# A change to a kernel

A Trainium2 kernel in raw Bass. Each change is traced through the code before it is run; then its result is given, and at the end why.

## The inputs

From the reference program:

~~~python
kernel_name = 'mk_decoder_postln_d2_seqx_r8_4c479e'
~~~

The reference program's inputs, by name, type and shape:

~~~text
x: float32 [16, 128, 256]
ctx_2048: float32 [16, 128, 256]
L0_attn_Wq: float32 [256, 256]
L0_attn_bq: float32 [256]
L0_attn_Wk: float32 [256, 256]
L0_attn_bk: float32 [256]
L0_attn_Wv: float32 [256, 256]
L0_attn_bv: float32 [256]
L0_attn_Wo: float32 [256, 256]
L0_attn_bo: float32 [256]
L0_xattn_gamma: float32 []
L0_ffn_w_gate: float32 [1024, 256]
L0_ffn_w_up: float32 [1024, 256]
L0_ffn_w_down: float32 [256, 1024]
L1_attn_q_a_w: float32 [256, 192]
L1_attn_q_a_ln_w: float32 [192]
L1_attn_q_b_w: float32 [192, 3072]
L1_attn_kv_a_w: float32 [256, 1088]
L1_attn_kv_a_ln_w: float32 [64]
L1_attn_kv_b_w: float32 [64, 4096]
L1_attn_o_w: float32 [2048, 256]
L1_ffn_router_w: float32 [8, 256]
L1_ffn_shared_gate: float32 [176, 256]
L1_ffn_shared_up: float32 [176, 256]
L1_ffn_shared_down: float32 [256, 176]
L1_ffn_w_gate: float32 [8, 176, 256]
L1_ffn_w_up: float32 [8, 176, 256]
L1_ffn_w_down: float32 [8, 256, 176]
~~~

## The kernel

This version passes the check below. Parts that the changes do not touch are left out, as marked.

~~~python
from collections import namedtuple
from contextlib import ExitStack
import numpy as np
from concourse import mybir
F32 = mybir.dt.float32
BF16 = mybir.dt.bfloat16
I32 = mybir.dt.int32
FP8 = mybir.dt.float8e4
ALU = mybir.AluOpType
ACT = mybir.ActivationFunctionType
AX = mybir.AxisListType
B, S, D = 16, 128, 256
# ... lines 13 to 64 left out
        self.one = sb("one", [128, 1], F32)
# ... lines 66 to 128 left out
def cross_attention(nc, sh, named, begun, tiles, x_in, q_parts, x_out, ctx_t_in, older, gamma_in=None):
    H, SCALE = 8, float(HD) ** -0.5
    wait = wait_from(begun)
# ... lines 132 to 134 left out
    NM, NR, MP, PT, OT, RD, RN = tiles.NM, tiles.NR, tiles.MP, tiles.PT, tiles.OT, tiles.RD, tiles.RN
# ... lines 136 to 217 left out
    def tensor(pe):
        def scores(n):
            b, h = n // H, n % H
            if h == 0:
                wait(pe, stack_loaded[b % 4], 32 * len(RUNS) * (b // 4 + 1))
            wait(pe, max_done, n - 2)
            for qc in range(2):
                last = pe.matmul(p_s[n % 3][:, qc, :], QS[b % 4][0:STACK, h, 128 * qc:128 * qc + 128],
                                 KS[b % 4][0:STACK, h, :], start=True, stop=True)
            last.then_inc(scores_ready, 1)
# ... lines 228 to 242 left out
        def weigh(b, g):
# ... lines 244 to 247 left out
            elif b == 0:
# ... lines 249 to 275 left out
        for n in range(LEAD):
            if n == 2 and first:
                pe.wait_ge(older["x_free"], B + len(WEIGHTS_AT))
            elif n == 2:
                pe.wait_ge(older["q_act"], 2 * B)
                pe.wait_ge(older["q_dve"], 2 * B)
            scores(n)
# ... lines 283 to 293 left out
        def slot(n):
# ... lines 295 to 298 left out
            if n + LEAD < H * B:
                scores(n + LEAD)
# ... lines 301 to 316 left out
    def vector(dve):
        def maxima(n):
            b, h = n // H, n % H
            wait(dve, scores_ready, n + 1)
            if h % 4 == 0:
                wait(dve, part_steps, 4 * (n // 4 - 3))
            dve.tensor_reduce(NM[b % 2][:, h, :], p_s[n % 3][:, :, :], AX.X, ALU.max,
                              negate=True).then_inc(max_done, 1)
        def divide(b):
# ... lines 326 to 359 left out
        for n in range(LEAD):
            maxima(n)
            yield "score", n
        def slot(n):
            b, h = n // H, n % H
            if n + LEAD < H * B:
                maxima(n + LEAD)
            if h == 4 and b >= 1:
                divide(b - 1)
# ... lines 369 to 373 left out
        divide(B - 1)
# ... lines 375 to 438 left out
    def scalar(act):
# ... lines 440 to 445 left out
        def exps(n):
            g, j = n // 4 % 2, n % 4
            wait(act, shifted_ready, n + 1)
            if j == 0:
                wait(act, pv_done, n // 4 - 1)
            act.activation(PT[g][:, j, :, :], p_e[n % 2][:, :, :], ACT.Exp,
                           scale=SCALE).then_inc(exp_done, 1)
# ... lines 453 to 458 left out
        def slot(n):
            b, h = n // H, n % H
            exps(n)
# ... lines 462 to 522 left out
def self_attention(nc, sh, named, banks, x_in, x_t_in, ctx_in, weights_in, biases_in, bv_in, w_out_in, b_out_in, mx_in, absorb_in,
# ... lines 524 to 526 left out
    with ExitStack() as ctx:
# ... lines 528 to 567 left out
        PT = [sb(f"pt{u}", [128, 4, 128], F32) for u in range(2)]
# ... lines 569 to 571 left out
        AT = sb("at", [128, KC, S], F32)
# ... lines 573 to 718 left out
        def tensor(pe):
# ... lines 720 to 770 left out
            def scores(b, g):
                n = G * b + g
                if g == 0:
                    pe.wait_ge(stack_loaded[b % 3], STACK_LOADS * (b // 3 + 1))
                wait(pe, max_done, n - 1)
                pe.matmul(p_s[g % 2][:, :, :], sh.identb[:, :], sh.mask_qk[:, :, :], start=True, stop=False,
                          skip_group_check=True)
                for j, (h, c) in enumerate(heads(g)):
                    last = pe.matmul(p_s[g % 2][:, j, :], QS[b % 3][:, h, tok(c)], KS[b % 3][:, h, tok(c)],
                                     start=False, stop=(j == 3), skip_group_check=True)
                last.then_inc(scores_ready, 1)
# ... lines 782 to 835 left out
            for g in range(G):
                scores(0, g)
            pe.wait_ge(const_ready, 7)
            turn_max(0, 0)
            def step(b):
                for g in range(G):
# ... lines 842 to 846 left out
                    if later(b):
                        scores(b + 1, g)
# ... lines 849 to 875 left out
        def vector(dve):
# ... lines 877 to 890 left out
            def quantize(t, steps):
                n, k = t // 4, t % 4
                for s in steps:
                    wait(dve, quant_steps, WEIGHT_STEPS * t + s)
                    if s == 0 and k == 0:
                        dve.wait_ge(raw_loaded[n], 16 if n == 0 else 32)
                    if s == 8:
                        wait(dve, mx_scaled, t)
                    weight_step(dve, s, raw[n][:, HALF * k:HALF * (k + 1)], scratch,
                                UP_SCALE if n == 1 else 1.0).then_inc(quant_steps, 1)
            def maxima(b, g):
                dve.wait_ge(scores_ready, G * b + g + 1)
                if g % 2 == 0 and b >= 2:
                    dve.wait_ge(part_steps, 4 * (2 * (b - 2) + g // 2) + 4)
                dve.tensor_reduce(NM[b % 2][:, 4 * g:4 * g + 4], p_s[g % 2][:, :, :], AX.X, ALU.max,
                                  negate=True).then_inc(max_done, 1)
            def divide(b):
# ... lines 908 to 946 left out
            for g in range(G):
                maxima(0, g)
            def step(b):
                chunk = 1 <= b <= 12
                for g in range(G):
                    if later(b):
                        maxima(b + 1, g)
                    if g == 0 and b >= 2:
                        normalise(b - 2)
                    if g == 1 and b:
                        divide(b - 1)
# ... lines 958 to 965 left out
                    if chunk:
                        quantize(b - 1, ((0, 1, 2), (3, 4, 5), (6, 7), (8, 9, 10))[g])
# ... lines 968 to 972 left out
            divide(B - 1)
# ... lines 974 to 1061 left out
        def scalar(act):
# ... lines 1063 to 1156 left out
            def exps(b, g):
                n = G * b + g
                act.wait_ge(shifted_ready, n + 1)
                wait(act, pv_done, n - 1)
                act.activation(PT[g % 2][:, :, :], p_e[g % 2][:, :, :], ACT.Exp, scale=SCALE).then_inc(exp_done, 1)
# ... lines 1162 to 1184 left out
            def step(b):
                if b:
                    copy_out(b - 1)
                for g in range(G):
                    exps(b, g)
# ... lines 1190 to 1303 left out
def mx_latent_attention(nc, sh, named, tiles, banks, older, x_in, x_out, q_out, experts_in, q_a_in, kv_a_latent_in, kv_a_rope_in):
    G, SCALE = 4, float(NOPE + ROPE) ** -0.5
    QKL = Q_LORA + LATENT
    with ExitStack() as ctx:
# ... lines 1308 to 1340 left out
        PT = [sb(f"la_pt{u}", [128, 4, 128], F32) for u in range(2)]
# ... lines 1342 to 1362 left out
        x_scaled, inner_scaled = sem("x_scaled"), sem("inner_scaled")
# ... lines 1364 to 1432 left out
        def tensor(pe):
            def turn_x(m):
                pe.wait_ge(x_scaled, m + 1)
                wait(pe, mx_ln_steps, 1 if m == 1 else 3 * (m - 2) + 1)
                for c in range(KC):
                    last = pe.transpose(p_x[:, c, :], QX[:, 128 * c:128 * c + 128], sh.identb[:, :])
                last.then_inc(mx_turned, 1)
            def gates(m):
                pe.wait_ge(mx_copied, m + 1)
                wait(pe, inner_copied, 1 if m == 1 else m - 1)
                for f in range(2):
                    for c in range(KC):
                        last = pe.matmul(p_m[f][:, :], QXT[:, c, :], sh.w_gate[:, c, HALF * f:HALF * (f + 1)],
                                         start=(c == 0), stop=(c == KC - 1))
                    last.then_inc(gates_ready, 1)
            def ups(m):
                for f in range(2):
                    pe.wait_ge(gated, 2 * m + f + 1)
                    for c in range(KC):
                        last = pe.matmul(p_m[f][:, :], QXT[:, c, :], sh.w_up[:, c, HALF * f:HALF * (f + 1)],
                                         start=(c == 0), stop=(c == KC - 1))
                    last.then_inc(ups_ready, 1)
            def turn_inner(m):
                pe.wait_ge(inner_scaled, m + 1)
                if m == 0:
                    pe.wait_ge(inner_done, 1)
                elif real(m + 1):
                    pe.wait_ge(inner_done, 2 * (m + 1) + 1)
                else:
                    pe.wait_ge(inner_copied, m)
                for k in range(8):
                    last = pe.transpose(p_i[:, k, :], QI[:, 128 * k:128 * k + 128], sh.identb[:, :])
                last.then_inc(inner_turned, 1)
            def down(m):
                pe.wait_ge(inner_copied, m + 1)
                if m == 0:
                    pe.wait_ge(inner_done, 2)
                elif real(m + 1):
                    pe.wait_ge(inner_done, 2 * (m + 1) + 2)
                else:
                    pe.wait_ge(mx_ln_steps, 3 * (m - 1) + 1)
                for k in range(8):
                    last = pe.matmul(p_d, QIT[:, k, :], sh.w_down[:, k, :], start=(k == 0), stop=(k == 7))
                last.then_inc(down_ready, 1)
            def f0(b):
                pe.wait_ge(xm_done, b + 1)
                wait(pe, q_dve, 2 * b)
                for c in range(KC):
                    last = pe.transpose(p_f[0][:, 128 * c:128 * c + 128], XM[b % 3][:, 128 * c:128 * c + 128], sh.ident[:, :])
                last.then_inc(x_turned, 1)
            def f1(b):
                pe.wait_ge(x_copied, b + 1)
                if b == 0:
                    pe.wait_ge(weights_loaded, 48)
                wait(pe, ln_steps, 3 * (b - 2) + 1)
                for c in range(KC):
                    last = pe.matmul(p_f[1][:, 0:QKL], XT[:, c, :], WA[:, c, :], start=(c == 0), stop=(c == KC - 1))
                last.then_inc(qa_ready, 1)
            def rope(b, n):
                if n == 0:
                    pe.wait_ge(x_copied, b + 1)
                else:
                    pe.wait_ge(qa_normed, 2 * b + 2)
                for k in range(4):
                    pair_at = 128 * (4 * n + k)
                    for c in range(KC):
                        last = pe.matmul(p_f[n][:, 128 * k:128 * k + 128], WR[:, c, pair_at:pair_at + 128],
                                         XT[:, c, :], start=(c == 0), stop=(c == KC - 1))
                last.then_inc(rope_ready, 1)
            def f4(b):
                pe.wait_ge(qa_normed, 2 * b + 2)
                pe.wait_ge(rope_act, b + 1)
                pe.transpose(p_f[0][:, 0:128], QN[:, 0:128], sh.ident[:, :])
                pe.transpose(p_f[0][:, 128:256], QN[:, 128:256], sh.ident[:, :])
                pe.transpose(p_f[0][:, 256:384], LL[b % 2][:, 0:128], sh.ident[:, :]).then_inc(qn_turned, 1)
            def queries(b, n):
# ... lines 1509 to 1512 left out
                    pe.wait_ge(q_act, 2 * b + 1)
                    pe.wait_ge(q_dve, 2 * b + 1)
                for odd in range(2):
                    for j in range(4):
                        pe.matmul(p_f[1 - odd][:, 128 * j:128 * j + 128], sh.q_w[:, 0, 8 * n + 4 * odd + j, :], QT[:, 0, :],
                                  start=(j == 0), stop=False, skip_group_check=True)
                for j in range(4):
                    for odd in range(2):
                        rows = slice(64 * odd, 64 * odd + 64)
                        last = pe.matmul(p_f[1 - odd][:, 128 * j:128 * j + 128], sh.q_w[rows, 1, 8 * n + 4 * odd + j, :],
                                         QT[rows, 1, :], start=False, stop=(j == 3), skip_group_check=True)
                last.then_inc(q_ready, 1)
            def project(b):
                pe.wait_ge(heads_act, 2 * b + 2)
                pe.wait_ge(heads_dve, 2 * b + 2)
                pe.wait_ge(q_act, 2 * min(b + 2, B))
                for k in range(8):
                    last = pe.matmul(p_f[1][:, 0:D], HT[:, k, :], sh.vo_w[:, k, :], start=(k == 0), stop=(k == 7))
                last.then_inc(ret_ready, 1)
            def scores(b, g):
                n = G * b + g
                if g == 0:
                    pe.wait_ge(latent_placed, 2 * b + 2)
                    pe.wait_ge(rope_act, b + 1)
                if g == 2:
                    pe.wait_ge(rope_dve, b + 1)
                if g % 2:
                    pe.wait_ge(q_dve, 2 * b + g // 2 + 1)
                else:
                    pe.wait_ge(q_act, 2 * b + g // 2 + 1)
                if n < 2:
                    pe.matmul(p_s[g % 2][:, :, :], sh.identb[:, :], sh.mask_qk[:, :, :], start=True, stop=False,
                              skip_group_check=True)
                else:
                    pe.wait_ge(mask_set, n - 1)
                for j in range(4):
                    last = pe.matmul(p_s[g % 2][:, j, :], QQ[b % 2][:, 4 * g + j, :], KK[b % 2][:, 4 * g + j, :],
                                     start=False, stop=(j == 3), skip_group_check=True)
                last.then_inc(scores_ready, 1)
            def turn_exps(b, g):
                n = G * b + g
                pe.wait_ge(normed, n + 1)
                wait(pe, p_copied, n)
                for j in range(4):
                    last = pe.transpose(p_t[:, j, :], PQ[g % 2][:, j, :], sh.ident[:, :])
                last.then_inc(p_turned, 1)
            def weigh(b, g):
                n = G * b + g
                pe.wait_ge(p_copied, n + 1)
                if g % 2:
                    pe.wait_ge(heads_act, 2 * b + g // 2 + 1)
                else:
                    wait(pe, heads_dve, 2 * b + g // 2)
                exps = PT[g % 2][:, :, :].rearrange("p (k o) s -> p k o s", o=2)
                for odd in range(2):
                    rows = slice(LATENT * odd, LATENT * (odd + 1))
                    last = pe.matmul(p_o[rows, :, :], LL[b % 2][:, rows], exps[:, :, odd, :], start=True, stop=True)
                last.then_inc(pv_done, 1)
            def step(c):
                now, later, inner, gate = real(c), real(c + 1), c > -2 and real(c + 2), real(c + 3)
                if c == -2:
                    turn_inner(0)
                    yield c, "turned"
                    down(0)
# ... lines 1577 to 1582 stand in the diff
                    turn_x(c + 3)
                if now:
                    scores(c, 2)
                    turn_exps(c, 1)
                    weigh(c, 0)
                if later:
                    f1(c + 1)
                if gate:
                    gates(c + 3)
                if now:
                    scores(c, 3)
                    weigh(c, 1)
                yield c, 0
                if later:
                    rope(c + 1, 0)
                if now:
                    turn_exps(c, 2)
                if gate:
                    ups(c + 3)
                if later:
                    rope(c + 1, 1)
                yield c, 1
                if now:
                    weigh(c, 2)
                yield c, 2
                if later:
                    f4(c + 1)
                if inner:
                    turn_inner(c + 2)
                if now:
                    turn_exps(c, 3)
                yield c, 3
                if later:
                    queries(c + 1, 0)
                if now:
                    weigh(c, 3)
                yield c, 4
                if inner:
                    down(c + 2)
                if later:
                    scores(c + 1, 0)
                    queries(c + 1, 1)
                    scores(c + 1, 1)
                if now:
                    project(c)
                if later:
                    turn_exps(c + 1, 0)
            pe.wait_ge(older["max_done"], 8 * B)
            for c in range(-AHEAD, B):
                yield c
                yield from step(c)
        def scalar(act):
            def copy_x(m):
                act.wait_ge(mx_turned, m + 1)
                wait(act, ups_ready, 2 * m)
                act.activation(QXT[:, :, :], p_x, ACT.Copy).then_inc(mx_copied, 1)
            def tanh_gates(m):
                for f in range(2):
                    act.wait_ge(gates_ready, 2 * m + f + 1)
                    wait(act, inner_done, 2 * (m - 1) + f + 1)
                    act.activation(SG[f][:, :], p_m[f][:, :], ACT.Tanh, scale=0.5).then_inc(tanh_done, 1)
            def copy_inner(m):
                act.wait_ge(inner_turned, m + 1)
                wait(act, down_ready, m)
                act.activation(QIT[:, :, :], p_i, ACT.Copy).then_inc(inner_copied, 1)
            def f0(b):
                act.wait_ge(x_turned, b + 1)
                wait(act, rope_ready, 2 * b)
                act.activation(XT[:, :, :], p_f[0][:, 0:256].rearrange("p (c s) -> p c s", c=KC), ACT.Copy).then_inc(x_copied, 1)
            def f1(b):
                act.wait_ge(qa_ready, b + 1)
                wait(act, squares, 2 * b)
                wait(act, rms_steps, 2 * (b - 1) + 1)
                for n, part in enumerate((slice(0, Q_LORA), slice(Q_LORA, QKL))):
                    act.activation(SQ[:, part], p_f[1][:, part], ACT.Square, scale=float(part.stop - part.start) ** -0.5,
                                   accum_out=SS[:, n:n + 1]).then_inc(squares, 1)
            def rope0(b):
                act.wait_ge(rope_ready, 2 * b + 1)
                wait(act, scores_ready, G * (b - 2) + 2)
                for odd in range(2):
                    rows = slice(64 * odd, 64 * odd + 64)
                    to = KK[b % 2][rows, 0:8, :].rearrange("p (k o) s -> p k o s", o=2)[:, :, odd, :]
                    last = act.activation(to, p_f[0][rows, :].rearrange("p (k s) -> p k s", k=4), ACT.Copy)
                last.then_inc(rope_act, 1)
            def f4(b):
                act.wait_ge(qn_turned, b + 1)
                wait(act, q_ready, 2 * b)
                wait(act, latent_placed, 2 * b)
                act.activation(QT[:, :, :], p_f[0][:, 0:256].rearrange("p (c s) -> p c s", c=2), ACT.Copy)
                act.activation(LT[:, :], p_f[0][:, 256:384], ACT.Copy).then_inc(qn_copied, 1)
            def queries(b, g):
                act.wait_ge(q_ready, 2 * b + g // 2 + 1)
                wait(act, scores_ready, G * (b - 2) + g + 1)
                act.activation(QQ[b % 2][:, 4 * g:4 * g + 4, :], p_f[(5 + g) % 2][:, :].rearrange("p (j s) -> p j s", j=4),
                               ACT.Copy).then_inc(q_act, 1)
            def heads(b, g):
                n = G * b + g
                act.wait_ge(pv_done, n + 1)
                if g == 0:
                    wait(act, ret_ready, b)
                act.activation(HT[:, 2 * g:2 * g + 2, :], p_o[:, :, :], ACT.Copy).then_inc(heads_act, 1)
            def exps(b, g):
                n = G * b + g
                act.wait_ge(max_done, n + 1)
                wait(act, p_turned, n - 1)
                for j in range(4):
                    last = act.activation(PQ[g % 2][:, j, :], p_s[g % 2][:, j, :], ACT.Exp,
                                          bias=NM[b % 2][:, 4 * g + j:4 * g + j + 1],
                                          accum_out=SM[g % 2][:, j:j + 1])
                last.then_inc(exp_done, 1)
            def set_mask(b, g):
                n = G * b + g
                if 2 <= n < G * B:
                    wait(act, exp_done, n - 1)
                    act.activation(p_s[g % 2][:, :, :], sh.mask_qk[:, :, :], ACT.Copy).then_inc(mask_set, 1)
            def step(c):
# ... lines 1699 to 1704 stand in the diff
                    copy_x(c + 3)
                if now:
                    exps(c, 2)
                    heads(c, 0)
                if later:
                    f1(c + 1)
                if gate:
                    tanh_gates(c + 3)
                if now:
                    exps(c, 3)
                if later:
                    rope0(c + 1)
                if now:
                    heads(c, 2)
                if later:
                    f4(c + 1)
                if inner:
                    copy_inner(c + 2)
                if later:
                    set_mask(c + 1, 0)
                    set_mask(c + 1, 1)
                    queries(c + 1, 0)
                    queries(c + 1, 2)
                    exps(c + 1, 0)
                    set_mask(c + 1, 2)
                    exps(c + 1, 1)
                    set_mask(c + 1, 3)
            for c in range(-AHEAD, B):
                yield c
                step(c)
        def vector(dve):
            def silu_twice(m):
                for f in range(2):
                    dve.wait_ge(tanh_done, 2 * m + f + 1)
                    dve.scalar_tensor_tensor(SG[f][:, :], SG[f][:, :], 1.0, p_m[f][:, :], ALU.add, ALU.mult).then_inc(gated, 1)
            def inner(m):
                for f in range(2):
                    dve.wait_ge(ups_ready, 2 * m + f + 1)
                    dve.wait_ge(gated, 2 * m + f + 1)
                    wait(dve, grid_steps, MX_STEPS * (m - 1) + PRODUCT_STEP + 1)
                    at = slice(D + HALF * f, D + HALF * (f + 1))
                    dve.tensor_tensor(XI[(m + 1) % 2][:, at], p_m[f][:, :], SG[f][:, :], ALU.mult).then_inc(inner_done, 1)
            def quantize(k, steps):
                part = grid_part(k)
                blocks = slice(part.start // MX, part.stop // MX)
                w = {what: tile[:, blocks if what in ("top", "inverse", "half") else part] for what, tile in grid.items()}
                for s in steps:
                    wait(dve, grid_steps, MX_STEPS * k + s)
                    if s == 0 and k < B:
                        dve.wait_ge(xi_loaded[k % 2], 16 * (k // 2 + 1))
                    if s == 0 and k:
                        dve.wait_ge(inner_done, 2 * k)
                    if s == HALF_STEP:
                        wait(dve, x_scaled, min(k, B))
                        wait(dve, inner_scaled, k - 1)
                    mx_step(dve, s, XI[k % 2][:, part], w).then_inc(grid_steps, 1)
            def mx_residual(m):
                dve.wait_ge(down_ready, m + 1)
                dve.wait_ge(mr_loaded[m % 2], 16 * (m // 2 + 1))
                wait(dve, xm_done, m)
                dve.tensor_tensor(MY[:, :], p_d, MR[m % 2][:, :], ALU.add).then_inc(mx_ln_steps, 1)
                dve.wait_ge(mx_ln_steps, 3 * m + 1)
                dve.bn_stats(MST6[:, :], MY[:, :]).then_inc(mx_ln_steps, 1)
                wait(dve, aggregation, aggregations_before_mx(m))
# ... lines 1769 to 1772 left out
            def mx_normalise(m):
                dve.wait_ge(mx_rstd_steps, 2 * m + 2)
                wait(dve, ln_steps, 3 * (m - 3) + 1)
                dve.tensor_scalar(XM[m % 3][:, :], MY[:, :], MMV[:, 0:1], MRS[:, 1:2], ALU.subtract,
                                  ALU.mult).then_inc(xm_done, 1)
            def maxima(b, g):
                dve.wait_ge(scores_ready, G * b + g + 1)
                wait(dve, exp_done, G * (b - 2) + g + 1)
                dve.tensor_reduce(NM[b % 2][:, 4 * g:4 * g + 4], p_s[g % 2][:, :, :], AX.X, ALU.max,
                                  negate=True).then_inc(max_done, 1)
            def norm_qa(b):
# ... lines 1784 to 1788 left out
                                  p_f[1][:, 128:Q_LORA].unsqueeze(1).to_broadcast([128, 2, Q_LORA - 128]),
                                  RQ[:, 0:1], SCALE, ALU.mult, ALU.mult).then_inc(qa_normed, 1)
                dve.scalar_tensor_tensor(LL[b % 2][:, 0:2 * LATENT].rearrange("p (n l) -> p n l", n=2),
                                         p_f[1][:, Q_LORA:QKL].unsqueeze(1).to_broadcast([128, 2, LATENT]),
                                         RQ[:, 1:2], sh.kv_ln[:, :, :], ALU.mult, ALU.mult).then_inc(qa_normed, 1)
            def rope1(b):
                dve.wait_ge(rope_ready, 2 * b + 2)
                wait(dve, scores_ready, G * (b - 2) + 4)
                for odd in range(2):
                    rows = slice(64 * odd, 64 * odd + 64)
                    to = KK[b % 2][rows, 8:16, :].rearrange("p (k o) s -> p k o s", o=2)[:, :, odd, :]
                    last = dve.tensor_copy(to, p_f[1][rows, :].rearrange("p (k s) -> p k s", k=4))
                last.then_inc(rope_dve, 1)
            def queries(b, g):
                dve.wait_ge(q_ready, 2 * b + g // 2 + 1)
                wait(dve, scores_ready, G * (b - 2) + g + 1)
                dve.tensor_copy(QQ[b % 2][:, 4 * g:4 * g + 4, :],
                                p_f[(5 + g) % 2][:, :].rearrange("p (j s) -> p j s", j=4)).then_inc(q_dve, 1)
            def heads(b, g):
                n = G * b + g
                dve.wait_ge(pv_done, n + 1)
                dve.tensor_copy(HT[:, 2 * g:2 * g + 2, :], p_o[:, :, :]).then_inc(heads_dve, 1)
            def copy_exps(b, g):
                n = G * b + g
                dve.wait_ge(p_turned, n + 1)
                wait(dve, pv_done, n - 1)
                dve.tensor_copy(PT[g % 2][:, :, :], p_t[:, :, :]).then_inc(p_copied, 1)
            def divide(b, g):
                n = G * b + g
                dve.wait_ge(exp_done, n + 1)
                wait(dve, normed, n - 1)
                dve.reciprocal(RD[g % 2][:, :], SM[g % 2][:, :]).then_inc(inverted, 1)
                dve.wait_ge(inverted, n + 1)
                dve.tensor_tensor(PQ[g % 2][:, :, :], PQ[g % 2][:, :, :], broadcast_inner(RD[g % 2][:, :], 128),
                                  ALU.mult).then_inc(normed, 1)
            def residual(b):
                dve.wait_ge(ret_ready, b + 1)
                wait(dve, xn_done, b)
                dve.tensor_tensor(Y[:, :], p_f[1][:, 0:D], XM[b % 3][:, :], ALU.add).then_inc(ln_steps, 1)
                dve.wait_ge(ln_steps, 3 * b + 1)
                dve.bn_stats(ST6[:, :], Y[:, :]).then_inc(ln_steps, 1)
                dve.wait_ge(aggregation, aggregations_before_la(b))
                dve.wait_ge(ln_steps, 3 * b + 2)
                wait(dve, rstd_steps, 2 * b)
                carry_waits(dve, sh, aggregation)
                dve.bn_aggr(MV[:, :], ST6[:, :]).then_inc(ln_steps, 1)
            def normalise(b):
                dve.wait_ge(rstd_steps, 2 * b + 2)
                wait(dve, xn_stored[b % 2], 16 * STORES * (b // 2))
                dve.tensor_scalar(XN[b % 2][:, :], Y[:, :], MV[:, 0:1], RS[:, 1:2], ALU.subtract,
                                  ALU.mult).then_inc(xn_done, 1)
            def step(c):
                now, later, down, gate = real(c), real(c + 1), c > -2 and real(c + 2), real(c + 3)
                k = c + 4
                grid_now = 0 <= k <= B
                if now:
                    maxima(c, 2)
                    copy_exps(c, 1)
                    if c:
                        normalise(c - 1)
                    divide(c, 2)
                    maxima(c, 3)
                    heads(c, 1)
                yield c, 0
# ... lines 1853 to 1863 stand in the diff
                yield c, 1
                if gate:
                    inner(c + 3)
# ... lines 1867 to 1873 stand in the diff
                if now:
                    copy_exps(c, 3)
                yield c, 3
                if grid_now:
                    quantize(k, (1, 2, 3))
                if later:
                    queries(c + 1, 1)
                if now:
                    heads(c, 3)
# ... lines 1883 to 1888 stand in the diff
                    maxima(c + 1, 0)
                if grid_now:
                    quantize(k, (5, 6))
                if later:
                    queries(c + 1, 3)
                    maxima(c + 1, 1)
                if down:
                    mx_normalise(c + 2)
                if later:
                    divide(c + 1, 0)
                    divide(c + 1, 1)
                    copy_exps(c + 1, 0)
                if now:
                    residual(c)
            for c in range(-AHEAD, B):
                yield c
                yield from step(c)
            yield "last"
            normalise(B - 1)
        def gpsimd(pool):
            def scale_x(k):
                part = grid_part(k)
                pool.wait_ge(grid_steps, MX_STEPS * (k + 1))
                wait(pool, mx_turned, k)
                scale_mx(pool, QX[:, :], {"rounded": grid["rounded"][:, 0:D], "half": grid["half"][:, 0:D // MX]}).then_inc(x_scaled, 1)
            def scale_inner(m):
                pool.wait_ge(grid_steps, MX_STEPS * (m + 2))
                wait(pool, inner_turned, m)
                scale_mx(pool, QI[:, :], {"rounded": grid["rounded"][:, D:D + INNER],
                                          "half": grid["half"][:, D // MX:(D + INNER) // MX]}).then_inc(inner_scaled, 1)
            def mx_rstd(m):
                pool.wait_ge(mx_ln_steps, 3 * m + 3)
                wait(pool, xm_done, m)
                pool.tensor_tensor(MRS[:, 0:1], MMV[:, 1:2], sh.ln_eps[:, :], ALU.add).then_inc(mx_rstd_steps, 1)
                pool.wait_ge(mx_rstd_steps, 2 * m + 1)
                pool.tensor_tensor(MRS[:, 1:2], MRS[:, 0:1], sh.minus_half[:, :], ALU.pow).then_inc(mx_rstd_steps, 1)
            def rms(b):
                pool.wait_ge(squares, 2 * b + 2)
                wait(pool, qa_normed, 2 * b)
                pool.tensor_tensor(SE[:, :], SS[:, :], sh.rms_eps[:, :].to_broadcast([128, 2]), ALU.add).then_inc(rms_steps, 1)
                pool.wait_ge(rms_steps, 2 * b + 1)
                pool.tensor_tensor(RQ[:, :], SE[:, :], sh.minus_half[:, :].to_broadcast([128, 2]), ALU.pow).then_inc(rms_steps, 1)
            def place_latent(b):
                pool.wait_ge(qn_copied, b + 1)
                wait(pool, scores_ready, G * (b - 1))
                pool.wait_ge(rms_steps, 2 * b + 2)
                wait(pool, split_steps, 4 * (b - 1))
                for odd in range(2):
                    rows = slice(64 * (1 - odd), 64 * (1 - odd) + 64)
                    to = KK[b % 2][rows, :, :].rearrange("p (k o) s -> p k o s", o=2)[:, :, odd, :]
                    pool_copy(pool, sh, to, LT[rows, :].unsqueeze(1).to_broadcast([64, 8, S]), rows).then_inc(latent_placed, 1)
                    pool.wait_ge(latent_placed, 2 * b + odd + 1)
            def rstd(b):
                pool.wait_ge(ln_steps, 3 * b + 3)
                wait(pool, xn_done, b)
                pool.tensor_tensor(RS[:, 0:1], MV[:, 1:2], sh.ln_eps[:, :], ALU.add).then_inc(rstd_steps, 1)
                pool.wait_ge(rstd_steps, 2 * b + 1)
                pool.tensor_tensor(RS[:, 1:2], RS[:, 0:1], sh.minus_half[:, :], ALU.pow).then_inc(rstd_steps, 1)
            def split(b):
                pool.wait_ge(xn_done, b + 1)
                wait(pool, xn_stored[b % 2], 16 * STORES * (b // 2))
                wait(pool, split_steps, 4 * b)
                split3(pool, XN[b % 2][:, :], parts[b % 2], rest[:, :], split_steps, 4 * b,
                       lambda to, x: pool_copy(pool, sh, to, x))
            def step(c):
                later, down = real(c + 1), c > -2 and real(c + 2)
                if c == 2:
                    load_experts(pool, sh, experts_in)
# ... lines 1957 to 1967 stand in the diff
                if later:
                    place_latent(c + 1)
                if real(c + 4):
                    scale_x(c + 4)
                if down:
                    mx_rstd(c + 2)
            for c in range(-AHEAD, B):
                yield c
                yield from step(c)
            yield "last"
            rstd(B - 1)
            split(B - 1)
        return Stage(sync, tensor, vector, gpsimd, scalar,
                     dict(mx_ln_steps=mx_ln_steps, q_act=q_act, q_dve=q_dve, exp_done=exp_done, p_copied=p_copied,
                          heads_act=heads_act, heads_dve=heads_dve, ln_steps=ln_steps, xn_stored=xn_stored,
                          stores=STORES))
EXPERTS, EI = 8, 176
ALL_EI = EXPERTS * EI
UNITS = EXPERTS // 2
UW = 2 * EI
CHUNKS = ALL_EI // 128
EULER = 2.718281828459045
ROUTE_STEPS = 9
def mixture_feed_forward(nc, sh, ctx, ended, banks, older, x_in, out, shared_in_t, shared_down_t):
    SHARED_W = 2 * EI + EXPERTS
    def sb(what, shape, dt):
        return ctx.enter_context(nc.sbuf_tensor(f"mf_{what}", shape, dt))
    begun = {}
    wait = wait_from(begun)
    def sem(what):
        held, count = ended[what]
        begun[held.num] = count
        return held
    WS = sb("ws", [128, KC, SHARED_W], F32)
    SD = sb("sd", [128, 2, D], F32)
    XF = [sb(f"xf{u}", [S, D], F32) for u in range(2)]
    XT = sb("xt", [128, KC, S], F32)
    XTB = [sb(f"xtb{u}", [128, KC, S], BF16) for u in range(2)]
    XR = [sb(f"xr{u}", [S, D], F32) for u in range(2)]
    SSIG = sb("ssig", [S, EI], F32)
    HS = sb("hs", [S, 2 * 128], F32)
    HST = sb("hst", [128, 2, S], F32)
    SIG = [sb(f"sig{k}", [S, UW], F32) for k in range(2)]
    HE = [sb(f"he{u}", [S, ALL_EI], BF16) for u in range(2)]
    HET = sb("het", [128, CHUNKS, S], BF16)
    IOTA = sb("iota", [S, EXPERTS], F32)
    EB = sb("eb", [S, EXPERTS], F32)
    NMX = sb("nmx", [S, 1], F32)
    LG = sb("lg", [S, EXPERTS], F32)
    EX = sb("ex", [S, EXPERTS], F32)
    SUM = sb("sum", [S, 1], F32)
    T8 = sb("t8", [S, 8], F32)
    I8 = sb("i8", [S, 8], mybir.dt.uint32)
    IF = sb("if", [S, 2], F32)
    RSUM = sb("rsum", [S, 1], F32)
    W2 = sb("w2", [S, 2], F32)
    C0 = sb("c0", [S, EXPERTS], F32)
    C1 = sb("c1", [S, EXPERTS], F32)
    COMB = [sb(f"comb{u}", [S, EXPERTS], F32) for u in range(2)]
    Y = sb("y", [S, D], F32)
    ST6 = sb("stats", [S, 6], F32)
    MV = sb("mv", [S, 2], F32)
    RS = sb("rstd", [S, 2], F32)
    XN = [sb(f"xn{u}", [S, D], F32) for u in range(2)]
# ... lines 2032 to 2092 left out
    def tensor(pe):
        def turn_x(i, u):
            b = 2 * i + u
            wait(pe, xf_loaded[u], 16 * (i + 1))
            wait(pe, x_copied, b)
            wait(pe, ln_steps, 3 * (b - 3) + 1)
            for c in range(KC):
                last = pe.transpose(p_x[:, 0, 128 * c:128 * c + 128], XF[u][:, 128 * c:128 * c + 128], sh.ident[:, :])
            last.then_inc(x_turned, 1)
# ... lines 2102 to 2126 left out
        def turn_inner(i, u, part):
# ... lines 2128 to 2145 left out
        def down(b):
# ... lines 2147 to 2158 left out
        turn_x(0, 0)
        shared(0, 0)
        def pair(i):
            for u in range(2):
# ... lines 2163 to 2166 left out
                if later:
                    turn_x(*later)
# ... lines 2169 to 2174 left out
                if not is_first(b):
                    down(b - 1)
                turn_inner(i, u, 0)
                turn_inner(i, u, 1)
        for i in range(PAIRS):
            yield from pair(i)
        down(B - 1)
    def scalar(act):
        def copy_x(b):
            wait(act, x_turned, b + 1)
            wait(act, shared_ready, b)
            wait(act, xb_copied, b)
            act.activation(XT[:, :, :], p_x[:, 0, :].rearrange("p (c s) -> p c s", c=KC), ACT.Copy).then_inc(x_copied, 1)
# ... lines 2188 to 2196 left out
        def copy_inner(b, part):
            wait(act, inner_turned, 2 * b + part + 1)
            wait(act, ret_ready, b)
            if part == 0:
                act.activation(HET[:, 0:8, :], p_h[:, :, :], ACT.Copy).then_inc(inner_copied, 1)
            else:
                act.activation(HET[:, 8:CHUNKS, :].rearrange("p k s -> p (k s)"),
                               p_k[:, 256:448].bitcast(BF16), ACT.Copy)
                act.activation(HST[:, :, :], p_k[:, 0:256].rearrange("p (c s) -> p c s", c=2),
                               ACT.Copy).then_inc(inner_copied, 1)
        copy_x(0)
        yield "copied"
        sigmoid_shared(0)
        def pair(i):
            for u in range(2):
# ... lines 2212 to 2215 left out
                if later:
                    copy_x(b + 1)
# ... lines 2218 to 2222 left out
                copy_inner(b, 0)
                copy_inner(b, 1)
# ... lines 2225 to 2358 left out
def two_layers(nc, d, out):
    with ExitStack() as ctx:
# ... lines 2361 to 2411 left out
        def _(pe):
# ... lines 2413 to 2434 left out
            until(two, (-2, "down"))
# ... lines 2436 to 2585 left out
~~~

## The check

Each version is built for the chip and then run in the instruction-level simulator with its race detector on. The run must end, and the outputs must be finite and agree with the reference within bounds. A version can fail by a data race, a semaphore race, a deadlock, NaN or inf, wrong values, a read of memory that it has not written, or a refusal by the build. The simulator fills memory that was never written with NaN and refuses most reads of bytes that still belong to an earlier tile.

## Change 1, to the kernel above

~~~diff
--- before.py
+++ after.py
@@ -1577,6 +1577,23 @@
                     yield c, "down"
                 if c == -1:
                     pe.wait_ge(older["ln_steps"], 3 * (B - 1) + 1)
+                if c == -1:
+                    f0(0)
+                    f1(0)
+                    rope(0, 0)
+                    turn_x(2)
+                    gates(2)
+                    rope(0, 1)
+                    f4(0)
+                    ups(2)
+                    queries(0, 0)
+                    turn_inner(1)
+                    scores(0, 0)
+                    queries(0, 1)
+                    scores(0, 1)
+                    down(1)
+                    turn_exps(0, 0)
+                    return
                 if later:
                     f0(c + 1)
                 if gate:
@@ -1699,6 +1716,23 @@
                 now, later, inner, gate = real(c), real(c + 1), c > -2 and real(c + 2), real(c + 3)
                 if c == -2:
                     copy_inner(0)
+                if c == -1:
+                    f0(0)
+                    f1(0)
+                    rope0(0)
+                    copy_x(2)
+                    tanh_gates(2)
+                    f4(0)
+                    set_mask(0, 0)
+                    set_mask(0, 1)
+                    queries(0, 0)
+                    copy_inner(1)
+                    queries(0, 2)
+                    exps(0, 0)
+                    set_mask(0, 2)
+                    exps(0, 1)
+                    set_mask(0, 3)
+                    return
                 if later:
                     f0(c + 1)
                 if gate:
@@ -1853,11 +1887,15 @@
                 if c == -2:
                     mx_residual(0)
                     yield c, "summed"
+                if c == -1:
+                    norm_qa(0)
                 if gate:
                     silu_twice(c + 3)
                 if c == -2:
                     mx_normalise(0)
-                if later:
+                if c == -1:
+                    rope1(0)
+                elif later:
                     norm_qa(c + 1)
                 if now:
                     copy_exps(c, 2)
@@ -1867,7 +1905,7 @@
                 if now:
                     divide(c, 3)
                 yield c, 2
-                if later:
+                if now and later:
                     rope1(c + 1)
                 if grid_now:
                     quantize(k, (0,))
@@ -1883,6 +1921,17 @@
                 yield c, 4
                 if grid_now:
                     quantize(k, (4,))
+                if c == -1:
+                    maxima(0, 0)
+                    quantize(k, (5, 6))
+                    queries(0, 3)
+                    maxima(0, 1)
+                    mx_residual(1)
+                    divide(0, 0)
+                    mx_normalise(1)
+                    divide(0, 1)
+                    copy_exps(0, 0)
+                    return
                 if down:
                     mx_residual(c + 2)
                 if later:
@@ -1957,11 +2006,12 @@
                 if c == -2:
                     mx_rstd(0)
                     yield c, 0
+                    rms(0)
                 if real(c - 1):
                     rstd(c - 1)
                 if down or c == -3:
                     scale_inner(max(c + 2, 0))
-                if later:
+                if later and c > -1:
                     rms(c + 1)
                 if real(c - 1):
                     split(c - 1)
~~~

### Trace

1. The diff, hunk by hunk.
- PE, `c == -1`: a new order with an early `return`. `rope(0,0)` moves ahead of `turn_x(2)` and `gates(2)`, `f4(0)` ahead of `ups(2)`, and `down(1)` behind `scores(0,1)`. Banks p_f[0], p_f[1], p_x, p_m, p_i, p_d, p_s, p_t. The yields `(c,0)` to `(c,4)` drop out at c = -1.
- ACT, `c == -1`: `f1(0)` and `rope0(0)` move ahead of `copy_x(2)`, and `copy_inner(1)` behind `queries(0,0)`.
- DVE, first hunk: `norm_qa(0)` goes ahead of `silu_twice(2)`, and `rope1(0)` ahead of `inner(2)`.
- DVE, second hunk: the later `rope1` is skipped at c = -1.
- DVE, third hunk: a new tail in which `mx_residual(1)` follows `maxima(0,1)`.
- Pool: `rms(0)` moves into c = -2, after `mx_rstd(0)` and ahead of `scale_inner(0)` and `scale_x(2)`.

2. Instruction sets. The PE, ACT and DVE lists at c = -1 hold the same calls as the old path with now false and later, inner and gate true. Each appears once, so all semaphore totals are unchanged. No new operand or buffer appears.

3. Does `rms(0)` at c = -2 block the pool? It waits `squares >= 2`, which needs ACT `f1(0)`, PE `f1(0)`, ACT `f0(0)`, PE `f0(0)` and `xm_done >= 1`. That last count comes from `mx_normalise(0)`, early in DVE c = -2, which waits for `mx_rstd(0)`, issued before `rms(0)`.
PE `f0(0)` comes after all of PE c = -2. There `inner` is false and `gate` true, and beside `down(0)` PE runs:
- `turn_inner(0)`, waiting `inner_scaled >= 1`. The clause `c == -3` runs `scale_inner(0)` in the previous step, and `down` is false at c = -2, so this is met.
- `turn_x(1)`, waiting `x_scaled >= 2`. This comes from `scale_x(1)`, called as `scale_x(c + 4)` at c = -3 after `scale_x(0)` at c = -4 (AHEAD is left out).
- `gates(1)` and `ups(1)`, which need only ACT and DVE c = -2.

`scale_x(2)`, now behind `rms(0)`, is first needed by `turn_x(2)`, which PE and ACT both place after `f1(0)`. This closes.

4. Does DVE c = -2 need the delayed pool work? `quantize(2, ...)` waits at HALF_STEP for `x_scaled >= 2` and `inner_scaled >= 1`, both from c = -3. `quantize(3)` at c = -1 waits for `x_scaled >= 3` and `inner_scaled >= 2`. `scale_x(2)` follows `rms(0)` and needs `grid_steps >= MX_STEPS*3`, from DVE c = -2. `scale_inner(1)` opens pool c = -1 with the same count and `inner_turned >= 1`. Neither depends on DVE c = -1.

5. A run of c = -1 by hand.
- PE `rope(0,0)` follows `x_copied`, and ACT `rope0(0)` gives `rope_act = 1`.
- DVE `norm_qa(0)` follows `rms(0)` and gives `qa_normed = 2`.
- PE `turn_x(2)` waits `mx_ln_steps >= 1`, then ACT `copy_x(2)` waits `ups_ready >= 4`. Both come from c = -2.
- PE `gates(2)`, ACT `tanh_gates(2)` (`inner_done` 3 and 4) and DVE `silu_twice(2)` follow.
- PE `rope(0,1)` gives `rope_ready = 2`, which releases DVE `rope1(0)`.
- PE `f4(0)` and `ups(2)` follow, then DVE `inner(2)`, then PE `queries(0,0)`.
- `turn_inner(1)` waits `inner_scaled >= 2` and `inner_done >= 5`, both met.
- `scores(0,0)` needs `place_latent(0)`, which sits behind `scale_inner(1)` and needs `qn_copied`. It also needs ACT `queries(0,0)`, which precedes `copy_inner(1)`.
- DVE `queries(0,1)` follows `quantize(3,(0..3))`, which needs `inner_done >= 6` from `inner(2)`.
- `down(1)` waits `inner_copied >= 2`. ACT `copy_inner(1)` precedes `queries(0,2)`.
- `mx_residual(1)` precedes `divide(0,0)`, and `down(1)` precedes `turn_exps(0,0)` on PE.
- `mx_normalise(1)` needs pool `mx_rstd(1)`, behind `scale_x(3)`, whose `grid_steps >= MX_STEPS*4` is complete after steps (5,6).

No cycle forms, so a deadlock is not found.

6. Which orders rested on issue position? p_f[0]: `rope(0,0)` waits `x_copied` for ACT's read, and `f4(0)` waits `rope_act >= 1`. p_f[1]: `rope(0,1)` waits `qa_normed >= 2`. Next, `queries(0,0)` writes p_f[1] (`p_f[1 - odd]`, odd = 0), which `rope1(0)` reads. Its waits for n = 0 are in left-out lines 1509 to 1512. An order also follows from the printed lines only through `inner(2)`, which PE waits on later, so the unchanged function's own waits decide this.

7. Do the MX banks alias? The allocation is left out, but the waits point to it:
- `turn_x` waits `mx_ln_steps` (p_d read), so p_x shares with p_d.
- `gates` waits `inner_copied` (p_i read), so p_i shares with p_m[0].
- `turn_inner` waits `inner_done` for f = 0, and `down` for f = 1, so p_d shares with p_m[1].

The sequence per bank is `turn_x(2)`, `gates(2)`, `ups(2)`, `turn_inner(1)`, `down(1)`, and its relative order is unchanged. `gates(2)` waits `mx_copied >= 3` and `inner_copied >= 1`. `ups(2)` waits `gated` 5 and 6. `down(1)` waits `inner_done >= 6`. At c = 0, `turn_x(3)` waits `mx_ln_steps >= 4`, the add of `mx_residual(1)`, and `gates(3)` waits `inner_copied >= 2`. Each writer has an explicit wait on the last reader.

8. Written-bits in p_s. `scores(0,0)` and `scores(0,1)` open with the `start=True` mask matmul. The Trainium skill's page "PSUM — Partial Sum Buffer" states that such a matmul clears bits only in the bank that holds its output. `down(1)` now comes after them in its own bank with its own `start=(k == 0)`, so the later `set_mask` seeding still finds the bits set.

9. SBUF hand-offs.
- `QXT`: `copy_x(2)` waits `ups_ready >= 4`.
- `QIT`: `copy_inner(1)` waits `down_ready >= 1`.
- `MY`: `mx_residual(1)` waits `xm_done >= 1`.
- `SG`: `tanh_gates(2)` waits `inner_done`.
- `QX`: `scale_x(2)` waits `mx_turned >= 2`.
- `KK[0]`: `rope1(0)` is read behind `rope_dve >= 1` in `scores(0,2)`.
- `SS`: ACT writes it before the pool reads it, under `squares >= 2`.

10. Hand-over from the earlier stage. PE keeps `older["ln_steps"]` ahead of the new block, and `rms(0)` and `norm_qa(0)` follow PE `f1(0)` through semaphores. `rms(0)` is now emitted after `yield c, 0` of pool c = -2. If the driver placed earlier-stage pool work between that point and c = -1, and `older["ln_steps"] >= 3*(B-1)+1` needed it, a cycle would form. The driver in `two_layers` is left out, as is any use of the dropped yields at c = -1 and the count `aggregations_before_mx(1)`. `mx_residual(1)` keeps its place among the `bn_aggr` callers of this stage.

11. Weighing. The printed lines show no cycle, no changed count and no unordered access. The riskiest new access is `rope(0,1)` and `down(1)` writing PSUM beside moved DVE readers, closed by `pe.wait_ge(qa_normed, 2 * b + 2)` and `pe.wait_ge(inner_done, 2 * (m + 1) + 2)`. The residual risks are the unseen waits of `queries(0,0)` against `rope1(0)` and the pool placement of `rms(0)` in the driver. The version is expected to pass.

Verdict before the run: it passes the check (chance of passing: 72 in 100).

### Result

The version failed with a data race.

~~~text
RaceCondition: Serialization hazard (Pool instruction with Q7 core 4 reading SBUF partitions 64-79 then Pool instruction with Q7 core 0 reading SBUF partitions 64-79): the earlier instruction is Pool instruction #522 and engine Pool is only synchronized with Pool instructions through #521 when the current instruction issues; two Q7 cores both reading, or both writing, the same 16 SBUF partitions at the same time can corrupt data and hang the Pool engine (seen on trn2 hardware). Make the Pool engine wait for the earlier instruction's completion before it issues the current one.
Earlier instruction:
I-16216 :  PL TensorTensor wait:S[ml_inner_turned]>=1 out=[dt.bfloat16@mx_qi_set:[[1024, 128], [1, 1024]]] in=[dt.bfloat16@mx_g_rounded_set+256:[[1280, 128], [1, 1024]], dt.float32@mx_g_half_set+8:[[40, 128], [1, 32], [0, 32]]] op=AluOpType.mult  update:S[ml_inner_scaled]++1
Current instruction:
I-16219 :  PL TensorTensor wait:S[ml_rms_steps]>=2 out=[dt.float32@ca_pt0_set+131072:[[2048, 64], [256, 8], [1, 128]]] in=[dt.float32@la_lt_set+8192:[[128, 64], [0, 8], [1, 128]], dt.float32@one_set+64:[[1, 64], [0, 8], [0, 128]]] op=AluOpType.mult  update:S[ml_latent_placed]++1
~~~

## Trying a fix

The earlier instruction, #522, is `scale_inner(1)`: it waits `ml_inner_turned>=1` and adds to `ml_inner_scaled`. The current one is the first copy of `place_latent(0)`, on rows 64 to 127. Cores count from the start partition, so core 0 serves partitions 64-79, which core 4 serves in #522. At c = -1 the old order was `scale_inner(1)`, `rms(0)`, `place_latent(0)`, and `rms_steps >= 2` covered all three. The added `rms(0)` at c = -2, with `if later and c > -1:`, puts that count before #522, so the wait proves nothing about it. A repair must supply a wait for #522's completion: `inner_scaled >= 2`, since `scale_inner(0)` at c = -3 gives 1. Placed in `place_latent` for b == 0, it keeps the early `rms(0)`. For b >= 1, `rms(b)` still follows `scale_inner(b + 1)`.

~~~diff
--- before.py
+++ after.py
@@ -1981,4 +1981,6 @@
                 pool.wait_ge(qn_copied, b + 1)
                 wait(pool, scores_ready, G * (b - 1))
+                if b == 0:
+                    pool.wait_ge(inner_scaled, 2)
                 pool.wait_ge(rms_steps, 2 * b + 2)
                 wait(pool, split_steps, 4 * (b - 1))
~~~

The wait orders the first half-height copy after #522, and the existing `latent_placed` waits order what follows. It cannot deadlock by itself: `scale_inner(1)` stands ahead of it on Pool and needs only `grid_steps` and `inner_turned` from c = -2. The next increment, by `scale_inner(2)`, is issued after the wait. The remaining risk is a fault hidden by the first: the unprinted waits of `queries(0, 0)` against `rope1(0)`, or the driver's use of dropped yields. Chance of passing: 83 in 100.

The patched version passed the check.

The run confirms that waiting for `scale_inner(1)` removes the reported race and exposes no second fault; the patched version was not run on a chip. The patch cures the fault and keeps `rms(0)` early. It gives up only the overlap of the two Pool instructions, as the original order did. In the cause, "covered all three" is false: the wait covered the two calls before `place_latent(0)`. "For b >= 1" fails at b = B - 1, where no `scale_inner(b + 1)` exists.

## Why change 1 failed

The rule comes from the message: two Q7 cores must not both read, or both write, the same 16 SBUF partitions at once, even in different buffers. Before the change, `pool.wait_ge(rms_steps, 2 * b + 2)` kept `place_latent(0)` behind `scale_inner(1)`, because `rms(0)` was issued after `scale_inner(1)`.

The Trainium skill's page "GPSIMD Engine Reference" says consecutive Pool instructions are no barrier between cores. On trn2, such a meeting has been seen to corrupt data and hang the engine, as the message says; whether the cores meet depends on timing.

The trace in hindsight. Step 5 set the pair side by side: "`place_latent(0)`, which sits behind `scale_inner(1)` and needs `qn_copied`". It tested this only for deadlock. No step asked what `rms(0)` had ordered at its old position, and step 9 looked only at pairs that share a buffer. Step 11 is therefore false in "no unordered access".

The printed code gives the hint. `place_latent` reads `LT`, not `RQ`, yet waits on `rms_steps`, a semaphore of its own engine, and waits on `latent_placed` after each 64-row copy. Both waits order Pool against itself, and the first no longer covered `scale_inner(1)` at b = 0.

Step 1 is false in "ahead of `scale_inner(0)`": that call runs at c = -3, as step 3 states. If the banks are shared as step 7 infers, its "Each writer has an explicit wait on the last reader" is false for `turn_x(2)`: `mx_ln_steps >= 1` counts `mx_residual(0)`, but `inner(1)` reads `p_m[1]` later. That order comes through `x_scaled >= 3`, since `quantize(2)` waits for `inner_done >= 4`. The lines that decide the residual risks of step 11, `queries(0,0)` against `rope1(0)` and the driver's placement of `rms(0)`, are left out and untouched by the patch; the check reports no fault in either.

To carry over. When a Pool instruction is moved, list the later Pool waits on its semaphore and check which earlier Pool instructions they covered at the old position. This matters wherever two Pool instructions start at different partitions, so that different cores serve the same 16 partitions, as with one that starts at partition 64 after one over all 128, even where the two share no buffer.
